# A change to a kernel

A Trainium2 kernel in Tile. Each change is traced through the code before it is run; then its result is given, and at the end why.

## The inputs

From the reference program:

~~~python
kernel_name = 'mk_perceiver_d1_seqx_r2_e246e9'
~~~

The reference program's inputs, by name, type and shape:

~~~text
x: float32 [8, 64, 512]
ctx_1024: float32 [8, 1601, 512]
L0_xattn_Wq: float32 [512, 512]
L0_xattn_bq: float32 [512]
L0_xattn_Wk: float32 [512, 512]
L0_xattn_bk: float32 [512]
L0_xattn_Wv: float32 [512, 512]
L0_xattn_bv: float32 [512]
L0_xattn_Wo: float32 [512, 512]
L0_xattn_bo: float32 [512]
L0_attn_Wk: float32 [512, 64]
L0_attn_Wv: float32 [512, 64]
L0_attn_Wq: float32 [8, 512, 64]
L0_attn_Wp: float32 [512, 512]
L0_attn_bp: float32 [512]
L0_ffn_rW: float32 [512, 8]
L0_ffn_rb: float32 [8]
L0_ffn_W1: float32 [8, 512, 2048]
L0_ffn_b1: float32 [8, 2048]
L0_ffn_W2: float32 [8, 2048, 512]
L0_ffn_b2: float32 [8, 512]
L0_ffn_sW1: float32 [2, 512, 2048]
L0_ffn_sb1: float32 [2, 2048]
L0_ffn_sW2: float32 [2, 2048, 512]
L0_ffn_sb2: float32 [2, 512]
~~~

## The kernel

This version passes the check below.

~~~python
from contextlib import ExitStack
import numpy as np
import concourse.bass as bass
import concourse.tile as tile
from concourse import mybir
from concourse.masks import make_identity
from concourse._compat import with_exitstack
F32 = mybir.dt.float32
U32 = mybir.dt.uint32
AF = mybir.ActivationFunctionType
ALU = mybir.AluOpType
AX = mybir.AxisListType
PSUM = bass.MemoryType.PSUM
P = 128
B, SQ, E = 8, 64, 512
SKV = 1601
NT = B * SQ
NTT = NT // P
NC = E // P
H1, HD1 = 16, 32
NG = H1 // 4
NP1 = H1 // 2
H2, HD2 = 8, 64
NP2 = H2 // 2
NEXP, NSH = 8, 2
HID = 2048
NHC = HID // P
EPS = 1e-5
NEG = -1e30
SEC = 512
CAPS = (256, 192, 160, 144, 128, 128, 128, 128)
OFFS = tuple(sum(CAPS[:k]) for k in range(NEXP))
TOT = sum(CAPS)
NOV = 6
ROWS = -(-(TOT + NOV * P) // P) * P
I32 = mybir.dt.int32
@with_exitstack
def perceiver_kernel(
    ctx: ExitStack,
    tc: tile.TileContext,
    x, ctxT, wqT, wkT, wvT, woT, bq, bk, bv, bo,
    aWk, aWv, aWq, aWp, abp,
    rW, rb, W1, b1, W2, b2, sW1, sb1, sW2, sb2,
    out,
):
    nc = tc.nc
    const = ctx.enter_context(tc.tile_pool(name="const", bufs=1))
    big = ctx.enter_context(tc.tile_pool(name="big", bufs=1))
    lnp = ctx.enter_context(tc.tile_pool(name="lnp", bufs=2))
    ident = const.tile([P, P], F32, name="ident")
    make_identity(nc, ident)
    eps_t = const.tile([P, 1], F32, name="eps_t")
    nc.vector.memset(eps_t, EPS)
    one_t = const.tile([P, 1], F32, name="one_t")
    nc.vector.memset(one_t, 1.0)
    res = big.tile([P, NTT, E], F32, name="res")
    nc.sync.dma_start(out=res, in_=x.rearrange("(tt p) e -> p tt e", p=P))
    def bias_cols(src, n, name):
        t = const.tile([P, n], F32, name=name)
        nc.scalar.dma_start(out=t, in_=src)
        return t
    def bias_row(src, n, name):
        t = const.tile([P, n], F32, name=name)
        nc.scalar.dma_start(out=t, in_=src.partition_broadcast(P))
        return t
    def load_w(pool, src, name):
        t = pool.tile([P, NC, src.shape[1]], F32, name=name)
        nc.scalar.dma_start(out=t, in_=src.rearrange("(c p) f -> p c f", p=P))
        return t
    def layernorm(tt, xn=None):
        st = lnp.tile([P, 6], F32, name="ln_st")
        nc.vector.bn_stats(st, res[:, tt, :])
        mv = lnp.tile([P, 2], F32, name="ln_mv")
        nc.vector.bn_aggr(mv, st)
        rs = lnp.tile([P, 1], F32, name="ln_rs")
        nc.scalar.activation(rs, mv[:, 1:2], AF.Sqrt, bias=eps_t)
        nc.vector.reciprocal(rs, rs)
        if xn is None:
            xn = lnp.tile([P, E], F32, name="ln_xn")
        nc.vector.tensor_scalar(xn, res[:, tt, :], mv[:, 0:1], rs, ALU.subtract, ALU.mult)
        return xn
    def transposed(xnT, tt, xn, pool, tag):
        pt = pool.tile([P, NC, P], F32, tag=tag, name=f"pt_{tag}")
        for c in range(NC):
            nc.tensor.transpose(pt[:, c, :], xn[:, c * P : (c + 1) * P], ident)
        nc.scalar.copy(xnT[:, :, tt * P : (tt + 1) * P], pt)
    with ExitStack() as ph:
        wp = ph.enter_context(tc.tile_pool(name="xw", bufs=1))
        cxp = ph.enter_context(tc.tile_pool(name="cx", bufs=3))
        kvp = ph.enter_context(tc.tile_pool(name="kv", bufs=2))
        atp = ph.enter_context(tc.tile_pool(name="at", bufs=2))
        tmp = ph.enter_context(tc.tile_pool(name="xt", bufs=3))
        accp = ph.enter_context(tc.tile_pool(name="acc", bufs=2))
        ps_kv = ph.enter_context(tc.tile_pool(name="ps_kv", bufs=3, space=PSUM))
        ps_s = ph.enter_context(tc.tile_pool(name="ps_s", bufs=3, space=PSUM))
        ps_o = ph.enter_context(tc.tile_pool(name="ps_o", bufs=1, space=PSUM))
        wk = load_w(wp, wkT, "wk")
        wv = load_w(wp, wvT, "wv")
        bk_t = bias_cols(bk, NC, "bk_t")
        bq_t = bias_cols(bq, NC, "bq_t")
        wq = load_w(wp, wqT, "wq")
        bv_t = bias_cols(bv, NC, "bv_t")
        bo_t = bias_row(bo, E, "bo_t")
        wo = load_w(wp, woT, "wo")
        secs = [(b, s0, min(SEC, SKV - s0)) for b in range(B) for s0 in range(0, SKV, SEC)]
        kv = {}
        attn = {}
        accs = {}
        def chunks(n):
            return [(c, min(P, n - c * P)) for c in range((n + P - 1) // P)]
        def kv_units(i):
            b, s0, n = secs[i]
            cx = cxp.tile([P, NC, SEC], F32, name="cx")
            nc.sync.dma_start(
                out=cx[:, :, :n], in_=ctxT[b, :, s0 : s0 + n].rearrange("(c p) s -> p c s", p=P)
            )
            kT = kvp.tile([P, NG, SEC], F32, name="kT")
            v = kvp.tile([P, SEC // P, NP1, 65], F32, name="v")
            kv[i] = (kT, v)
            def k_unit(g):
                ps = ps_kv.tile([P, SEC], F32, tag="kv", name="ps_k")
                for c in range(NC):
                    nc.tensor.matmul(
                        ps[:, :n], wk[:, c, g * P : (g + 1) * P], cx[:, c, :n],
                        start=c == 0, stop=c == NC - 1,
                    )
                nc.scalar.activation(kT[:, g, :n], ps[:, :n], AF.Identity, bias=bk_t[:, g : g + 1])
            def v_unit(t, w):
                ps = ps_kv.tile([P, E], F32, tag="kv", name="ps_v")
                for c in range(NC):
                    nc.tensor.matmul(
                        ps[:w], cx[:, c, t * P : t * P + w], wv[:, c, :],
                        start=c == 0, stop=c == NC - 1,
                    )
                nc.scalar.copy(v[:w, t, :, 0:64], ps[:w].rearrange("p (h d) -> p h d", d=64))
                nc.gpsimd.memset(v[:w, t, :, 64:65], 1.0)
            units = [lambda g=g: k_unit(g) for g in range(NG)]
            units += [lambda t=t, w=w: v_unit(t, w) for t, w in chunks(n)]
            return units
        qT = wp.tile([P, NG, NT], F32, name="qT")
        qbd = [wp.tile([P, NG, 4 * SQ], F32, name=f"qbd{j}") for j in range(2)]
        for t in qbd:
            nc.gpsimd.memset(t, 0.0)
        def score_units(i):
            b, s0, n = secs[i]
            kT, _ = kv[i]
            q = qbd[b % 2]
            if s0 == 0:
                for j in range(4):
                    nc.gpsimd.tensor_copy(
                        q[32 * j : 32 * j + 32, :, j * SQ : (j + 1) * SQ],
                        qT[32 * j : 32 * j + 32, :, b * SQ : (b + 1) * SQ],
                    )
            at = atp.tile([P, SEC // P, H1 * SQ], F32, name="at")
            attn[i] = at
            def unit(t, w, h):
                ps = ps_s.tile([P, 2, 4 * SQ], F32, tag="s", name="ps_s")
                for g in range(2):
                    nc.tensor.matmul(
                        ps[:w, g, :], kT[:, 2 * h + g, t * P : t * P + w], q[:, 2 * h + g, :],
                        start=True, stop=True,
                    )
                ps2 = ps[:w].rearrange("p g q -> p (g q)")
                neg = tmp.tile([P, 512], F32, name="neg")
                nc.scalar.activation(neg[:w], ps2, AF.Relu, scale=-1.0)
                pos = tmp.tile([P, 512], F32, name="pos")
                nc.scalar.activation(pos[:w], ps2, AF.Relu)
                nc.scalar.activation(neg[:w], neg[:w], AF.Identity, bias=one_t[:w])
                nc.vector.reciprocal(neg[:w], neg[:w])
                nc.gpsimd.tensor_add(at[:w, t, h * 512 : (h + 1) * 512], pos[:w], neg[:w])
            return [lambda t=t, w=w, h=h: unit(t, w, h) for t, w in chunks(n) for h in range(2)]
        tails = []
        def out_units(i):
            b, s0, n = secs[i]
            at, (_, v) = attn.pop(i), kv.pop(i)
            if s0 == 0:
                accs[b] = accp.tile([P, NP1, 65], F32, name="acc_o")
            acc = accs[b]
            cs = chunks(n)
            bank = {}
            def unit(p):
                half = p // 4
                if p % 4 == 0:
                    bank[half] = ps_o.tile([P, 4, 65], F32, tag=f"o{half}", name=f"ps_o{half}")
                ps = bank[half]
                for t, w in cs:
                    nc.tensor.matmul(
                        ps[:, p % 4, :], at[:w, t, p * P : (p + 1) * P], v[:w, t, p, :],
                        start=t == 0, stop=t == cs[-1][0],
                    )
                if p % 4 == 3:
                    dst = acc[:, half * 4 : half * 4 + 4, :]
                    if s0 == 0:
                        nc.vector.tensor_copy(dst, ps)
                    else:
                        nc.vector.tensor_add(dst, ps, dst)
                if p == NP1 - 1 and s0 + n == SKV:
                    tails.append(lambda: finish(b))
            return [lambda p=p: unit(p) for p in range(NP1)]
        ctT = {}
        def finish(b):
            acc = accs.pop(b)
            rec = accp.tile([P, NP1, 1], F32, name="rec")
            nc.vector.reciprocal(rec, acc[:, :, 64:65])
            cn = accp.tile([P, NP1, 64], F32, name="cn")
            nc.vector.tensor_tensor(cn, acc[:, :, 0:64], rec.to_broadcast([P, NP1, 64]), ALU.mult)
            pt = ps_kv.tile([P, NG, P], F32, tag="kv", name="pt_o")
            for g in range(NG):
                nc.tensor.transpose(
                    pt[:, g, :], cn[:, 2 * g : 2 * g + 2, :].rearrange("p a d -> p (a d)"), ident
                )
            if b % 2 == 0:
                ctT[b // 2] = accp.tile([P, NG, P], F32, name="ctT")
            dst = ctT[b // 2]
            for j in range(4):
                r = slice(32 * j, 32 * j + 32)
                c0 = (j % 2) * SQ
                nc.vector.tensor_tensor(
                    dst[r, :, (b % 2) * SQ : (b % 2 + 1) * SQ],
                    pt[r, :, c0 : c0 + SQ],
                    bv_t[r].rearrange("p (g o) -> p g o", o=1).to_broadcast([32, NG, SQ]),
                    ALU.add,
                )
            if b % 2:
                tails.append(lambda: project(b // 2))
        def project(tt):
            c = ctT.pop(tt)
            ps = ps_kv.tile([P, E], F32, tag="kv", name="ps_wo")
            for g in range(NG):
                nc.tensor.matmul(ps, c[:, g, :], wo[:, g, :], start=g == 0, stop=g == NG - 1)
            nc.vector.tensor_add(res[:, tt, :], ps, res[:, tt, :])
        for u in kv_units(0):
            u()
        xnT = big.tile([P, NC, NT], F32, name="xnT")
        for tt in range(NTT):
            transposed(xnT, tt, layernorm(tt), ps_kv, "kv")
            nc.gpsimd.tensor_add(res[:, tt, :], res[:, tt, :], bo_t)
        for g in range(NG):
            ps = ps_kv.tile([P, NT], F32, tag="kv", name="ps_q")
            for c in range(NC):
                nc.tensor.matmul(
                    ps, wq[:, c, g * P : (g + 1) * P], xnT[:, c, :], start=c == 0, stop=c == NC - 1
                )
            nc.vector.tensor_scalar(
                qT[:, g, :], ps, bq_t[:, g : g + 1], float(1.0 / np.sqrt(HD1)), ALU.add, ALU.mult
            )
        for i in range(len(secs) + 2):
            streams = []
            if i + 1 < len(secs):
                streams.append(kv_units(i + 1))
            if i < len(secs):
                streams.append(score_units(i))
            if 0 <= i - 1 < len(secs):
                streams.append(out_units(i - 1))
            ready, tails[:] = list(tails), []
            order = sorted(
                ((k + 0.5) / len(s), n, k) for n, s in enumerate(streams) for k in range(len(s))
            )
            for j, (_, n, k) in enumerate(order):
                streams[n][k]()
                if j == len(order) // 2:
                    for u in ready:
                        u()
                    ready = []
            for u in ready:
                u()
        while tails:
            tails.pop(0)()
    w1p = ctx.enter_context(tc.tile_pool(name="w1", bufs=5))
    w2p = ctx.enter_context(tc.tile_pool(name="w2", bufs=5))
    NQ = 4
    QW = HID // NQ
    def load_quarter(a, bb, e, q):
        w1t = w1p.tile([P, NC, QW], F32, name="w1t")
        nc.sync.dma_start(
            out=w1t,
            in_=a[bass.ds(e, 1), :, q * QW : (q + 1) * QW].rearrange("o (c p) f -> p (o c) f", p=P),
        )
        w2t = w2p.tile([P, QW // P, E], F32, name="w2t")
        nc.sync.dma_start(
            out=w2t,
            in_=bb[bass.ds(e, 1), q * QW : (q + 1) * QW, :].rearrange("o (c p) d -> p (o c) d", p=P),
        )
        return w1t, w2t
    dram = ctx.enter_context(tc.tile_pool(name="slots", bufs=1, space=bass.MemoryType.DRAM))
    xs = dram.tile([ROWS, E], F32, name="xs")
    ys_d = dram.tile([ROWS, E], F32, name="ys_d")
    b1_t = const.tile([P, NSH, NHC], F32, name="b1_t")
    nc.scalar.dma_start(out=b1_t, in_=sb1)
    zero = const.tile([P, E], F32, name="zero")
    nc.gpsimd.memset(zero, 0.0)
    for t in (xs, ys_d):
        nc.gpsimd.dma_start(
            out=t.rearrange("(n p) e -> p n e", p=P),
            in_=zero.rearrange("p (o e) -> p o e", o=1).to_broadcast([P, ROWS // P, E]),
        )
    b2_t = const.tile([NSH + NEXP, E], F32, name="b2_t")
    nc.scalar.dma_start(out=b2_t[0:NSH, :], in_=sb2)
    nc.scalar.dma_start(out=b2_t[NSH:, :], in_=b2)
    rw_t = load_w(const, rW, "rw_t")
    rb_t = bias_row(rb, NEXP, "rb_t")
    with ExitStack() as ph:
        wp = ph.enter_context(tc.tile_pool(name="aw", bufs=1))
        sp = ph.enter_context(tc.tile_pool(name="as", bufs=2))
        ps_a = ph.enter_context(tc.tile_pool(name="ps_a", bufs=4, space=PSUM))
        ps_b = ph.enter_context(tc.tile_pool(name="ps_b", bufs=2, space=PSUM))
        wq = load_w(wp, aWq, "awq")
        wk = load_w(wp, aWk, "awk")
        wv = load_w(wp, aWv, "awv")
        abp_t = bias_row(abp, E, "abp_t")
        wpj = load_w(wp, aWp, "awp")
        ahead = [load_quarter(sW1, sW2, q // NQ, q % NQ) for q in range(5)]
        mask = wp.tile([P, 1, SQ], F32, name="mask")
        nc.gpsimd.memset(mask, 0.0)
        for j in range(2):
            m = mask[j * SQ : (j + 1) * SQ, 0, :]
            nc.gpsimd.affine_select(
                out=m, in_=m, compare_op=ALU.is_ge, fill=NEG, base=0,
                pattern=[[-1, SQ]], channel_multiplier=1,
            )
        xnT = big.tile([P, NC, NT], F32, name="xnT")
        for tt in range(NTT):
            transposed(xnT, tt, layernorm(tt), ps_a, "a")
            nc.gpsimd.tensor_add(res[:, tt, :], res[:, tt, :], abp_t)
        kT = wp.tile([HD2, NT], F32, name="akT")
        ps = ps_a.tile([P, NT], F32, tag="a", name="ps_ak")
        for c in range(NC):
            nc.tensor.matmul(ps[:HD2], wk[:, c, :], xnT[:, c, :], start=c == 0, stop=c == NC - 1)
        nc.vector.tensor_copy(kT, ps[:HD2])
        qh = wp.tile([HD2, B, H2, SQ], F32, name="aqh")
        for f in range(NC):
            ps = ps_a.tile([P, B, SQ], F32, tag="a", name="ps_aq")
            for c in range(NC):
                nc.tensor.matmul(
                    ps.rearrange("p b q -> p (b q)"), wq[:, c, f * P : (f + 1) * P], xnT[:, c, :],
                    start=c == 0, stop=c == NC - 1,
                )
            for j in range(2):
                nc.scalar.mul(
                    qh[:, :, 2 * f + j, :], ps[j * HD2 : (j + 1) * HD2], float(E ** -0.5)
                )
        v = wp.tile([SQ, B, HD2], F32, name="av")
        ps = ps_a.tile([P, B, HD2], F32, tag="a", name="ps_av")
        for b in range(B):
            for c in range(NC):
                nc.tensor.matmul(
                    ps[:SQ, b, :], xnT[:, c, b * SQ : (b + 1) * SQ], wv[:, c, :],
                    start=c == 0, stop=c == NC - 1,
                )
        nc.vector.tensor_copy(v, ps[:SQ])
        oT = wp.tile([P, NP2, NT], F32, name="aoT")
        def scores(tt):
            ps = ps_b.tile([P, 2 * NP2, SQ], F32, tag="b", name="ps_as")
            for bb in range(2):
                b = 2 * tt + bb
                for p in range(NP2):
                    nc.tensor.matmul(
                        ps[:, bb * NP2 + p, :],
                        qh[:, b, 2 * p : 2 * p + 2, :].rearrange("d h q -> d (h q)"),
                        kT[:, b * SQ : (b + 1) * SQ],
                        start=True, stop=True,
                    )
            shape = [P, 2 * NP2, SQ]
            s = sp.tile(shape, F32, name="s")
            nc.vector.tensor_tensor(s, ps, mask.to_broadcast(shape), ALU.add)
            mx = sp.tile([P, 2 * NP2, 1], F32, name="mx")
            nc.vector.tensor_reduce(mx, s, AX.X, ALU.max)
            nc.vector.tensor_tensor(s, s, mx.to_broadcast(shape), ALU.subtract)
            nc.scalar.activation(s, s, AF.Exp)
            sm = sp.tile([P, 2 * NP2, 1], F32, name="sm")
            nc.vector.tensor_reduce(sm, s, AX.X, ALU.add)
            nc.vector.reciprocal(sm, sm)
            nc.vector.tensor_tensor(s, s, sm.to_broadcast(shape), ALU.mult)
            return s
        def values(tt, s):
            for bb in range(2):
                b = 2 * tt + bb
                pt = ps_a.tile([P, NP2, P], F32, tag="a", name="pt_a")
                for p in range(NP2):
                    nc.tensor.transpose(pt[:SQ, p, :], s[:, bb * NP2 + p, :], ident)
                aT = sp.tile([SQ, H2 * SQ], F32, name="aT")
                nc.scalar.copy(aT, pt[:SQ].rearrange("p a r -> p (a r)"))
                po = ps_a.tile([P, NP2, 2, SQ], F32, tag="a", name="po_a")
                nc.tensor.matmul(
                    po[:HD2].rearrange("p a j q -> p (a j q)"), v[:, b, :], aT, start=True, stop=True
                )
                for j in range(2):
                    nc.vector.tensor_copy(
                        oT[j * HD2 : (j + 1) * HD2, :, b * SQ : (b + 1) * SQ], po[:HD2, :, j, :]
                    )
            ps = ps_a.tile([P, E], F32, tag="a", name="ps_ap")
            for p in range(NP2):
                nc.tensor.matmul(
                    ps, oT[:, p, tt * P : (tt + 1) * P], wpj[:, p, :],
                    start=p == 0, stop=p == NP2 - 1,
                )
            nc.vector.tensor_add(res[:, tt, :], ps, res[:, tt, :])
        pending = scores(0)
        for tt in range(NTT):
            nxt = scores(tt + 1) if tt + 1 < NTT else None
            values(tt, pending)
            pending = nxt
    gp = ctx.enter_context(tc.tile_pool(name="gate", bufs=1))
    hp = ctx.enter_context(tc.tile_pool(name="hid", bufs=3))
    xgp = ctx.enter_context(tc.tile_pool(name="xg", bufs=2))
    yp = ctx.enter_context(tc.tile_pool(name="yo", bufs=2))
    b1p = ctx.enter_context(tc.tile_pool(name="b1e", bufs=2))
    gat = ctx.enter_context(tc.tile_pool(name="gat", bufs=4))
    ps_h = ctx.enter_context(tc.tile_pool(name="ps_h", bufs=4, space=PSUM))
    ps_y = ctx.enter_context(tc.tile_pool(name="ps_y", bufs=1, space=PSUM))
    iota = gp.tile([P, NEXP], F32, name="iota")
    nc.gpsimd.iota(
        iota, pattern=[[1, NEXP]], base=0, channel_multiplier=0,
        allow_small_or_imprecise_dtypes=True,
    )
    ones = gp.tile([P, P], F32, name="ones")
    nc.gpsimd.memset(ones, 1.0)
    tri = gp.tile([P, P], F32, name="tri")
    nc.gpsimd.affine_select(
        out=tri, in_=ones, compare_op=ALU.is_gt, fill=0.0, base=0,
        pattern=[[1, P]], channel_multiplier=-1,
    )
    cap_t = gp.tile([P, NEXP], F32, name="cap_t")
    off_t = gp.tile([P, NEXP], F32, name="off_t")
    for k in range(NEXP):
        nc.gpsimd.memset(cap_t[:, k : k + 1], float(CAPS[k]))
        nc.gpsimd.memset(off_t[:, k : k + 1], float(OFFS[k]))
    xnT = big.tile([P, NC, NT], F32, name="xnT")
    xn = big.tile([P, NTT, E], F32, name="xn")
    for tt in range(NTT):
        transposed(xnT, tt, layernorm(tt, xn[:, tt, :]), ps_h, "h")
    NE = NSH + NEXP
    psg = ps_h.tile([P, NTT, NEXP], F32, tag="h", name="ps_g")
    for tt in range(NTT):
        for c in range(NC):
            nc.tensor.matmul(
                psg[:, tt, :], xnT[:, c, tt * P : (tt + 1) * P], rw_t[:, c, :],
                start=c == 0, stop=c == NC - 1,
            )
    gates = gp.tile([P, NTT, NEXP], F32, name="gates")
    nc.vector.tensor_tensor(
        gates, psg, rb_t.rearrange("p (o e) -> p o e", o=1).to_broadcast([P, NTT, NEXP]), ALU.add
    )
    top = gp.tile([P, NTT, 8], F32, name="top")
    idx = gp.tile([P, NTT, 8], U32, name="idx")
    for tt in range(NTT):
        nc.vector.max(top[:, tt, :], gates[:, tt, :])
        nc.vector.max_index(idx[:, tt, :], top[:, tt, :], gates[:, tt, :])
    idxf = gp.tile([P, NTT, 2], F32, name="idxf")
    nc.vector.tensor_copy(idxf, idx[:, :, 0:2])
    picks = gp.tile([P, 3, NTT, NEXP], F32, name="picks")
    iota_b = iota.rearrange("p (o e) -> p o e", o=1).to_broadcast([P, NTT, NEXP])
    for j in range(2):
        nc.vector.tensor_tensor(
            picks[:, j], iota_b, idxf[:, :, j : j + 1].to_broadcast([P, NTT, NEXP]), ALU.is_equal
        )
    nc.vector.tensor_add(picks[:, 2], picks[:, 0], picks[:, 1])
    pr = gp.tile([P, NTT, 2], F32, name="pr")
    wt = gp.tile([P, NTT, NE], F32, name="wt")
    def probabilities():
        nc.vector.tensor_tensor(
            pr, top[:, :, 0:2], top[:, :, 0:1].to_broadcast([P, NTT, 2]), ALU.subtract
        )
        nc.scalar.activation(pr, pr, AF.Exp)
        den = gp.tile([P, NTT, 1], F32, name="den")
        nc.vector.tensor_reduce(den, pr, AX.X, ALU.add)
        nc.vector.reciprocal(den, den)
        nc.vector.tensor_tensor(pr, pr, den.to_broadcast([P, NTT, 2]), ALU.mult)
        nc.vector.memset(wt[:, :, 0:NSH], 1.0 / NSH)
        sel = gp.tile([P, 2, NTT, NEXP], F32, name="sel")
        for j in range(2):
            nc.vector.tensor_tensor(
                sel[:, j], picks[:, j], pr[:, :, j : j + 1].to_broadcast([P, NTT, NEXP]), ALU.mult
            )
        nc.vector.tensor_add(wt[:, :, NSH:], sel[:, 0], sel[:, 1])
    probabilities()
    slot_i = gp.tile([P, 2, NTT], I32, name="slot_i")
    ord_i = gp.tile([P, NEXP], I32, name="ord_i")
    ovx_i = gp.tile([P, NOV + 1], I32, name="ovx_i")
    def row(t, n):
        return t.rearrange("p (o e) -> p o e", o=1).to_broadcast([P, n, NEXP])
    def route():
        both = picks[:, 2].rearrange("p t e -> p (t e)")
        pc = ps_h.tile([P, 2, NTT, NEXP], F32, tag="h", name="ps_c")
        nc.tensor.matmul(pc[:, 0].rearrange("p t e -> p (t e)"), tri, both, start=True, stop=True)
        nc.tensor.matmul(pc[:, 1].rearrange("p t e -> p (t e)"), ones, both, start=True, stop=True)
        before = gp.tile([P, NTT + 1, NEXP], F32, name="before")
        nc.vector.memset(before[:, 0, :], 0.0)
        for tt in range(NTT):
            nc.vector.tensor_add(before[:, tt + 1, :], before[:, tt, :], pc[:, 1, tt, :])
        rank = gp.tile([P, NTT, NEXP], F32, name="rank")
        nc.vector.tensor_add(rank, pc[:, 0], before[:, 0:NTT, :])
        count = before[:, NTT, :]
        key = gp.tile([P, NEXP], F32, name="key")
        nc.vector.scalar_tensor_tensor(key, count, float(NEXP), iota, ALU.mult, ALU.subtract)
        skey = gp.tile([P, 8], F32, name="skey")
        sidx = gp.tile([P, 8], U32, name="sidx")
        nc.vector.max(skey, key)
        nc.vector.max_index(sidx, skey, key)
        nc.vector.tensor_copy(ord_i, sidx)
        ordf = gp.tile([P, NEXP], F32, name="ordf")
        nc.vector.tensor_copy(ordf, sidx)
        shape = [P, NEXP, NEXP]
        place = gp.tile(shape, F32, name="place")
        nc.vector.tensor_tensor(
            place, ordf.rearrange("p (k o) -> p k o", o=1).to_broadcast(shape), row(iota, NEXP),
            ALU.is_equal,
        )
        work = gp.tile(shape, F32, name="work")
        cnt_k = gp.tile([P, NEXP], F32, name="cnt_k")
        nc.vector.tensor_tensor(work, place, row(count, NEXP), ALU.mult)
        nc.vector.tensor_reduce(cnt_k, work, AX.X, ALU.add)
        over = gp.tile([P, NEXP], F32, name="over")
        nc.vector.tensor_tensor(over, cnt_k, cap_t, ALU.subtract)
        nb = gp.tile([P, NEXP], F32, name="nb")
        nc.vector.tensor_single_scalar(nb, over, 0.0, op=ALU.is_gt)
        for m in (P, 2 * P):
            nc.vector.scalar_tensor_tensor(nb, over, float(m), nb, ALU.is_gt, ALU.add)
        upto = gp.tile([P, NEXP + 1], F32, name="upto")
        nc.vector.memset(upto[:, 0:1], 0.0)
        for k in range(NEXP):
            nc.vector.tensor_add(upto[:, k + 1 : k + 2], upto[:, k : k + 1], nb[:, k : k + 1])
        far_k = gp.tile([P, NEXP], F32, name="far_k")
        nc.vector.scalar_tensor_tensor(
            far_k, upto[:, 0:NEXP], float(P), cap_t, ALU.mult, ALU.subtract
        )
        nc.vector.tensor_scalar_add(far_k, far_k, float(TOT))
        by_e = {}
        for name, src in (("cap", cap_t), ("off", off_t), ("far", far_k)):
            nc.vector.tensor_tensor(
                work, place, src.rearrange("p (k o) -> p k o", o=1).to_broadcast(shape), ALU.mult
            )
            by_e[name] = gp.tile([P, NEXP], F32, name=f"{name}_e")
            nc.vector.tensor_reduce(
                by_e[name], work.rearrange("p k e -> p e k"), AX.X, ALU.add
            )
        near = gp.tile([P, NTT, NEXP], F32, name="near")
        nc.vector.tensor_tensor(near, rank, row(by_e["cap"], NTT), ALU.is_lt)
        nc.vector.tensor_sub(by_e["off"], by_e["off"], by_e["far"])
        nc.vector.tensor_tensor(near, near, row(by_e["off"], NTT), ALU.mult)
        nc.vector.tensor_tensor(rank, rank, row(by_e["far"], NTT), ALU.add)
        nc.vector.tensor_add(rank, rank, near)
        slot = gp.tile([P, 2, NTT, NEXP], F32, name="slot")
        for j in range(2):
            nc.vector.tensor_mul(slot[:, j], picks[:, j], rank)
        slot_f = gp.tile([P, 2, NTT], F32, name="slot_f")
        nc.vector.tensor_reduce(slot_f, slot, AX.X, ALU.add)
        nc.vector.tensor_copy(slot_i, slot_f)
        ovx = gp.tile([P, NOV + 1], F32, name="ovx")
        for j in range(NOV):
            nc.vector.tensor_single_scalar(nb, upto[:, 0:NEXP], float(j), op=ALU.is_le)
            nc.vector.scalar_tensor_tensor(
                over, upto[:, 1 : NEXP + 1], float(j), nb, ALU.is_gt, ALU.mult
            )
            nc.vector.tensor_mul(over, over, ordf)
            nc.vector.tensor_reduce(ovx[:, j : j + 1], over, AX.X, ALU.add)
        nc.vector.tensor_copy(ovx[:, NOV : NOV + 1], upto[:, NEXP : NEXP + 1])
        nc.vector.tensor_copy(ovx_i, ovx)
        for tt in range(NTT):
            for j in range(2):
                nc.gpsimd.indirect_dma_start(
                    out=xs[:, :],
                    out_offset=bass.IndirectOffsetOnAxis(ap=slot_i[:, j, tt : tt + 1], axis=0),
                    in_=xn[:, tt, :], in_offset=None,
                )
    def add_biases():
        pw = ps_h.tile([P, NTT, P], F32, tag="h", name="ps_wt")
        for tt in range(NTT):
            nc.tensor.transpose(pw[:NE, tt, :], wt[:, tt, :], ident)
        wT = gp.tile([NE, NTT, P], F32, name="wT")
        nc.vector.tensor_copy(wT, pw[:NE])
        for tt in range(NTT):
            ps = ps_h.tile([P, E], F32, tag="h", name="ps_b2")
            nc.tensor.matmul(ps, wT[:, tt, :], b2_t, start=True, stop=True)
            nc.vector.tensor_add(res[:, tt, :], ps, res[:, tt, :])
    outT = out.rearrange("(tt p) e -> tt p e", p=P)
    banks = [0]
    def bank(shape):
        t = ps_y.tile([P, E], F32, tag=f"y{banks[0] % 4}", name="y")
        banks[0] += 1
        n = int(np.prod(shape[1:]))
        t = t[:, :n]
        return t if len(shape) == 2 else t.rearrange("p (a b) -> p a b", a=shape[1])
    class Shared:
        def __init__(self, e):
            self.e = e
            self.w = {}
        def weights(self, q):
            if q not in self.w:
                k = self.e * NQ + q
                self.w[q] = ahead[k] if k < len(ahead) else load_quarter(sW1, sW2, self.e, q)
            return self.w[q]
        n = NT
        x = xnT
        def start(self):
            pass
        def bias(self, hc):
            return b1_t[:, self.e, hc : hc + 1]
        def second(self, hc, hT):
            if hc == 0:
                self.y = [bank([P, E]) for _ in range(NTT)]
            w2t = self.w[hc // (NHC // NQ)][1]
            for tt in range(NTT):
                nc.tensor.matmul(
                    self.y[tt], hT[:, tt * P : (tt + 1) * P], w2t[:, hc % (NHC // NQ), :],
                    start=hc == 0, stop=hc == NHC - 1,
                )
                if hc == NHC - 1:
                    nc.vector.scalar_tensor_tensor(
                        res[:, tt, :], self.y[tt], 1.0 / NSH, res[:, tt, :], ALU.mult, ALU.add
                    )
                    if self.e == NSH - 1:
                        nc.sync.dma_start(out=outT[tt], in_=res[:, tt, :])
    class Routed:
        def __init__(self, e, r0, n):
            self.e, self.r0, self.n = e, r0, n
            self.w = {}
            self.parts = [(s, min(P, n - s)) for s in range(0, n, P)]
            self.whole = n % P == 0
            self.b1e = None
        def weights(self, q):
            if self.b1e is None:
                if callable(self.e):
                    self.e = self.e()
                self.b1e = b1p.tile([P, 1, NHC], F32, name="b1e")
                nc.sync.dma_start(out=self.b1e, in_=b1[:, bass.ds(self.e, 1), :])
            if q not in self.w:
                self.w[q] = load_quarter(W1, W2, self.e, q)
            return self.w[q]
        def rows(self, t, s, w):
            return t[self.r0 + s : self.r0 + s + w, :] if isinstance(self.r0, int) else \
                t[bass.ds(self.r0 + s, w), :]
        def start(self):
            self.x = xgp.tile([P, NC, CAPS[0]], F32, name="xgT")
            for s, w in self.parts:
                xg = xgp.tile([P, E], F32, name="xg")
                nc.scalar.dma_start(out=xg[:w], in_=self.rows(xs, s, w))
                pt = ps_h.tile([P, NC, P], F32, tag="h", name="pt_x")
                for c in range(NC):
                    nc.tensor.transpose(pt[:, c, :w], xg[:w, c * P : (c + 1) * P], ident[:w, :w])
                nc.vector.tensor_copy(self.x[:, :, s : s + w], pt[:, :, :w])
            self.x = self.x[:, :, : self.n]
        def bias(self, hc):
            return self.b1e[:, 0, hc : hc + 1]
        def second(self, hc, hT):
            first, last = hc == 0, hc == NHC - 1
            w2t = self.w[hc // (NHC // NQ)][1][:, hc % (NHC // NQ), :]
            if self.whole:
                if first:
                    self.y = [bank([P, E]) for _ in self.parts]
                for y, (s, w) in zip(self.y, self.parts):
                    nc.tensor.matmul(y, hT[:, s : s + w], w2t, start=first, stop=last)
                if last:
                    for y, (s, w) in zip(self.y, self.parts):
                        yo = yp.tile([P, E], F32, name="yo")
                        nc.vector.tensor_copy(yo, y)
                        nc.scalar.dma_start(out=self.rows(ys_d, s, w), in_=yo)
                return
            if first:
                self.y = [bank([P, 2, self.n]) for _ in range(2)]
            for d in range(NC):
                nc.tensor.matmul(
                    self.y[d // 2][:, d % 2, :], w2t[:, d * P : (d + 1) * P], hT[:, : self.n],
                    start=first and d % 2 == 0, stop=last, skip_group_check=True,
                )
            if last:
                self.yT = yp.tile([P, NC, CAPS[1]], F32, name="yT")
                for h in range(2):
                    nc.vector.tensor_copy(self.yT[:, 2 * h : 2 * h + 2, : self.n], self.y[h])
                later.append(self.turn)
        def turn(self):
            for s, w in self.parts:
                pt = ps_h.tile([P, NC, P], F32, tag="h", name="pt_y")
                for d in range(NC):
                    nc.tensor.transpose(pt[:w, d, :], self.yT[:, d, s : s + w], ident)
                yo = yp.tile([P, E], F32, name="yo")
                nc.vector.tensor_copy(yo[:w], pt[:w].rearrange("p c d -> p (c d)"))
                nc.scalar.dma_start(out=self.rows(ys_d, s, w), in_=yo[:w])
    later = []
    def run(blocks, at=None):
        pending = None
        for n, blk in enumerate(blocks):
            for hc in range(NHC):
                w1t = blk.weights(hc // (NHC // NQ))[0]
                if hc == 0 and n == 0:
                    blk.start()
                f = (hc % (NHC // NQ)) * P
                ph = ps_h.tile([P, NT], F32, tag="h", name="ps_h")
                for c in range(NC):
                    nc.tensor.matmul(
                        ph[:, : blk.n], w1t[:, c, f : f + P], blk.x[:, c, :],
                        start=c == 0, stop=c == NC - 1,
                    )
                hT = hp.tile([P, NT], F32, name="hT")
                nc.scalar.activation(hT[:, : blk.n], ph[:, : blk.n], AF.Gelu, bias=blk.bias(hc))
                if pending is not None:
                    pending[0].second(*pending[1:])
                pending = (blk, hc, hT)
                if at and (n, hc) in at:
                    at[n, hc]()
                if hc == 3:
                    while later:
                        later.pop(0)()
                if hc == NHC - 3 and n + 1 < len(blocks):
                    blocks[n + 1].start()
        pending[0].second(*pending[1:])
        while later:
            later.pop(0)()
    def expert_in(t, k):
        return lambda: nc.values_load(
            t[0:1, k : k + 1], engines=[mybir.EngineType.SP], min_val=0, max_val=NEXP - 1,
            skip_runtime_bounds_check_because="an index that max_index gave among eight",
        )
    def combine():
        for tt in range(NTT):
            for j in range(2):
                g = gat.tile([P, E], F32, name="g")
                nc.gpsimd.indirect_dma_start(
                    out=g, out_offset=None, in_=ys_d[:, :],
                    in_offset=bass.IndirectOffsetOnAxis(ap=slot_i[:, j, tt : tt + 1], axis=0),
                )
                nc.vector.scalar_tensor_tensor(
                    res[:, tt, :], g, pr[:, tt, j : j + 1], res[:, tt, :], ALU.mult, ALU.add
                )
    run(
        [Shared(0)] + [Routed(expert_in(ord_i, k), OFFS[k], CAPS[k]) for k in range(NEXP)],
        at={(0, 3): route, (0, NHC // 2): add_biases},
    )
    n_over = nc.values_load(
        ovx_i[0:1, NOV : NOV + 1], min_val=0, max_val=NOV,
        skip_runtime_bounds_check_because="no routing of 512 tokens needs more blocks",
    )
    for j in range(NOV):
        with tc.If(n_over > j):
            run([Routed(expert_in(ovx_i, j), TOT + j * P, P)])
    run([Shared(1)], at={(0, 1): combine})
def kernel(**inputs):
    import concourse.bacc as bacc
    from concourse.bass_utils import run_bass_kernel_spmd
    a = {k: np.asarray(v) for k, v in inputs.items()}
    def cols(v):
        w = v.reshape(v.shape[:-1] + (-1, P))
        return np.moveaxis(w, -1, 0)
    arrays = {
        "x": a["x"].reshape(NT, E),
        "ctxT": a["ctx_1024"].transpose(0, 2, 1),
        "wqT": a["L0_xattn_Wq"].T,
        "wkT": a["L0_xattn_Wk"].T,
        "wvT": a["L0_xattn_Wv"].T,
        "woT": a["L0_xattn_Wo"].T,
        "bq": cols(a["L0_xattn_bq"]),
        "bk": cols(a["L0_xattn_bk"]),
        "bv": cols(a["L0_xattn_bv"]),
        "bo": a["L0_xattn_bo"],
        "aWk": a["L0_attn_Wk"],
        "aWv": a["L0_attn_Wv"],
        "aWq": a["L0_attn_Wq"].transpose(1, 0, 2).reshape(E, H2 * HD2),
        "aWp": a["L0_attn_Wp"],
        "abp": a["L0_attn_bp"],
        "rW": a["L0_ffn_rW"],
        "rb": a["L0_ffn_rb"],
        "W1": a["L0_ffn_W1"],
        "b1": cols(a["L0_ffn_b1"]),
        "W2": a["L0_ffn_W2"],
        "b2": a["L0_ffn_b2"],
        "sW1": a["L0_ffn_sW1"],
        "sb1": cols(a["L0_ffn_sb1"]),
        "sW2": a["L0_ffn_sW2"],
        "sb2": a["L0_ffn_sb2"],
    }
    nc = bacc.Bacc("TRN2", target_bir_lowering=False, num_devices=1)
    feed, args = {}, []
    for name, v in arrays.items():
        v = np.ascontiguousarray(v)
        feed[f"in_{name}_dram"] = v
        args.append(
            nc.dram_tensor(
                f"in_{name}_dram", v.shape, mybir.dt.from_np(v.dtype), kind="ExternalInput"
            ).ap()
        )
    args.append(nc.dram_tensor("out_dram", (NT, E), F32, kind="ExternalOutput").ap())
    with tile.TileContext(nc) as tc:
        perceiver_kernel(tc, *args)
    r = run_bass_kernel_spmd(nc, [feed], core_ids=[0])
    return r.results[0]["out_dram"].reshape(B, SQ, E)
~~~

## The check

Each version is built for the chip and then run in the instruction-level simulator with its race detector on. The run must end, and the outputs must be finite and agree with the reference within bounds. A version can fail by a data race, a semaphore race, a deadlock, NaN or inf, wrong values, a read of memory that it has not written, or a refusal by the build. The simulator fills memory that was never written with NaN and refuses most reads of bytes that still belong to an earlier tile. Tile gives a tile its slot at its first write; tiles of one tag take their slots in the order in which the code first writes them, while other ready work may be reordered; a deadlock over slots is found when the kernel is built.

## Change 1, to the kernel above

~~~diff
--- before.py
+++ after.py
@@ -708,7 +708,7 @@
             later.pop(0)()
     def expert_in(t, k):
         return lambda: nc.values_load(
-            t[0:1, k : k + 1], engines=[mybir.EngineType.SP], min_val=0, max_val=NEXP - 1,
+            t[0:1, bass.ds(k, 1)], engines=[mybir.EngineType.SP], min_val=0, max_val=NEXP - 1,
             skip_runtime_bounds_check_because="an index that max_index gave among eight",
         )
     def combine():
@@ -730,9 +730,8 @@
         ovx_i[0:1, NOV : NOV + 1], min_val=0, max_val=NOV,
         skip_runtime_bounds_check_because="no routing of 512 tokens needs more blocks",
     )
-    for j in range(NOV):
-        with tc.If(n_over > j):
-            run([Routed(expert_in(ovx_i, j), TOT + j * P, P)])
+    with tc.For_i(0, n_over) as j:
+        run([Routed(expert_in(ovx_i, j), TOT + j * P, P)])
     run([Shared(1)], at={(0, 1): combine})
 def kernel(**inputs):
     import concourse.bacc as bacc
~~~

### Trace

1. The diff, hunk by hunk.
- Hunk 1: `expert_in` slices `t[0:1, bass.ds(k, 1)]` in place of `t[0:1, k : k + 1]`. It touches `ord_i` (static k = 0..7) and `ovx_i` (k is now the loop value j). The load stays on `engines=[mybir.EngineType.SP]`.
- Hunk 2: six `tc.If` blocks become one `tc.For_i(0, n_over)` whose body is traced once. `r0 = TOT + j * P` becomes a register expression. It touches `xs`, `ys_d`, SBUF tags `b1e`, `w1t`, `w2t`, `xgT`, `xg`, `hT`, `yo`, PSUM tags `h` and `y0..y3`, and the counter `banks[0]`.

2. Static callers. With an int k, `bass.ds(k, 1)` names column k of `ord_i`, the same element as before. `route` writes it by `nc.vector.tensor_copy(ord_i, sidx)` at `(0, 3)` of the first `run`, before any `Routed.weights` call is traced.

3. Loop bound. `n_over` is loaded with no `engines` argument, from `ovx_i[0:1, NOV : NOV + 1]`, which holds `upto[:, NEXP]`. The old blocks ran for every j with `n_over > j`, that is j = 0..n_over-1, and the loop covers the same range. The call omits the step argument; the signature of `For_i` is not printed. For `n_over = 0` the old code ran no block, and the lowering of an empty loop is not printed either.

4. Would a stray trip at `n_over = 0` corrupt the result? Trip j = 0 reads `ovx[:, 0]`, a sum of `over * ordf` with every `over` zero, so expert 0. It reads `xs` rows 1264..1391, zero-filled by the `gpsimd.dma_start` from `zero`, and writes finite values to the same rows of `ys_d`. With no overflow every token has `near = 1`, so its slot is `off + rank < TOT`, and `combine` never gathers those rows. The output would be unchanged.

5. Row indices. TOT = 256+192+160+144+4·128 = 1264. ROWS = ceil((1264+768)/128)·128 = ceil(15.875)·128 = 2048.
- j = 0: rows 1264..1391.
- j = 3: rows 1648..1775.
- j = 5: rows 1904..2031, below 2048.
`rows` branches on `isinstance(self.r0, int)`, so the register case takes `t[bass.ds(self.r0 + s, w), :]` with s = 0, w = 128. These rows match `far_k = upto·128 - cap + TOT`. The column `bass.ds(j, 1)` is at most column 5 of the 7 columns (0..6) of `ovx_i`, all written by `nc.vector.tensor_copy(ovx_i, ovx)`.

6. Are the register-addressed operands legal? The `xs` load and the `ys_d` store are `nc.scalar.dma_start` with a register offset on the DRAM side; the SBUF sides `xg[:w]` and `yo` stay static, at 128 partitions. No cast, accumulate or transpose is asked, the features that the Trainium skill, "DMA: Bandwidth & Descriptors", ties to one descriptor generator. The offset needs j on ScalarE, and j is the loop's own value. The expert index `self.e` exists only on SP, and its users (`b1e` and both `load_quarter` DMAs) are all `nc.sync.dma_start`. The new form is a `values_load` from SBUF at a register column, an int32 element step that keeps 4-byte alignment. Whether the builder accepts that form is not printed.

7. Slots inside the body. Each tile is created, written and last read within one trip.
- `w1t` and `w2t`: 4 quarters each against `bufs=5`.
- `b1e`: one tile against 2. `xgT`, `xg` and `yo`: one each against 2.
- `hT`: `bufs=3`; tile hc is read by `second` during hc+1, so two are live.
- `h`: 4 slots, each freed by the Gelu or the copy.
Do the `ahead` tiles hold a slot across the loop? `ahead[4]` is quarter 0 of `Shared(1)` (k = 1·4+0 = 4 < 5), live until the last `run`. That leaves 4 slots per tag, exactly the 4 quarters of a trip, and each is released after its last matmul without waiting on anything past the loop.

8. PSUM accumulation. `n = P` gives `whole = True` and one `bank([P, E])`. The counter before the loop is 4 (Shared 0) + 2 (256) + 2·3 (192, 160, 144) + 4 = 16, so the body uses `y0` on every trip. `start=first` at hc = 0 clears the bank's written-bits, so trip j+1 overwrites instead of adding to trip j. `Shared(1)` now takes y1, y2, y3, y0, four distinct tags; formerly 22 gave y2, y3, y0, y1.

9. Order across trips and after the loop. Trip j+1 rewrites `y0`, `yo` and the weight slots only after the default back edge, a drain and an all-engine barrier. Trips write disjoint `ys_d` rows. `combine` gathers from `ys_d[:, :]`, the whole tile that the loop's store writes, so Tile records a read-after-write on that tile, with waits that it generates. `later` stays empty, because the `whole` branch returns before `later.append`, and `pending[0].second` is flushed inside the body.

10. Weighing. Indices, expert choice and slot counts reproduce the six `If` blocks, the banks differ without harm, and no step found a fault. The open points are the builder's handling of the register-indexed `values_load` and of the two-argument `For_i`; a refusal there would come first, at build, but no printed line shows one. The riskiest new access is the ScalarE store to `ys_d` at `TOT + j * P`, bounded by `max_val=NOV` (last row 2031 of 2048) and ordered before the gather of `ys_d[:, :]`. The version is expected to pass.

Verdict before the run: it passes the check (chance of passing: 66 in 100).

### Result

The version passed the check. It also gave the right result on a Trainium2 chip.

## Why change 1 passed

A near version deadlocked:

~~~text
DeadlockException: Deadlock detected!
Tile w1t_7524 (needed by I-7518, BassTileConditionalBlock from kernel.py::733) is waiting for a slot of tag 'w1t' (without tag= or offset=, a tile's tag is its name) of pool 'w1' (bufs=5); only 1 of that tag's slots is held (by w1t_5150), but this control-flow block can't start until as many are free as its body uses.
If the tiles on a line above must be live at the same time, raise bufs= for their tag or give some of them another tag.
  line 784, in kernel: with tile.TileContext(nc) as tc:
~~~

From that version to this one:

~~~diff
--- before.py
+++ after.py
@@ -709,5 +709,5 @@
     def expert_in(t, k):
         return lambda: nc.values_load(
-            t[0:1, k : k + 1], engines=[mybir.EngineType.SP], min_val=0, max_val=NEXP - 1,
+            t[0:1, bass.ds(k, 1)], engines=[mybir.EngineType.SP], min_val=0, max_val=NEXP - 1,
             skip_runtime_bounds_check_because="an index that max_index gave among eight",
         )
@@ -731,9 +731,6 @@
         skip_runtime_bounds_check_because="no routing of 512 tokens needs more blocks",
     )
-    with tc.If(n_over > 0):
-        run([Routed(expert_in(ovx_i, 0), TOT, P)])
-        for j in range(1, NOV):
-            with tc.If(n_over > j):
-                run([Routed(expert_in(ovx_i, j), TOT + j * P, P)])
+    with tc.For_i(0, n_over) as j:
+        run([Routed(expert_in(ovx_i, j), TOT + j * P, P)])
     run([Shared(1)], at={(0, 1): combine})
 def kernel(**inputs):
~~~

The tight spot is the `w1t` tag. `w1p` has `bufs=5`, and `ahead = [load_quarter(sW1, sW2, q // NQ, q % NQ) for q in range(5)]` leaves its fifth quarter live until `run([Shared(1)], ...)`, so 4 slots are free at the overflow stage. The deciding rule comes from the message: a control-flow block cannot start until as many slots are free as its body uses. The body under `with tc.For_i(0, n_over) as j:` holds one `Routed` block, `NQ = 4` quarters, exactly the 4 free slots; `w2t` counts the same. The six separate `tc.If` blocks of the original kernel also held one `Routed` block each.

The near version put the other five `tc.If` blocks inside `with tc.If(n_over > 0):`. That body traces 6·4 = 24 `w1t` tiles; the message shows that 4 free slots did not let it start, so it needed all 5. The one held slot, `w1t_5150`, is likely that fifth `ahead` quarter, whose reader `Shared(1)` comes after the block, so it is never released in time. Tile found this while building, so no program reached a chip.

Indices hold as well: `TOT + j * P` ends at row 2031 of `ROWS` = 2048, `start=first` restarts `y0` on each trip, and the default back edge drains between trips.

The trace in hindsight. The forecast was right. Step 7 decided it: `ahead[4]` holds one slot, and the 4 left match the 4 quarters of a trip. It argued from release order inside the trip; the message's rule makes that equality a requirement with no spare slot. Steps 3, 6 and 10 rested on unprinted builder behaviour: the pass settles that the two-argument `For_i` and the register-column `values_load` build. No run shows the value of `n_over`, so whether the loop ran empty, once or several times is not shown.

To carry over. When code is regrouped under `tc.If` or `tc.For_i`, find each tag with a slot held by a tile that is read after the block, and count the tiles of that tag in the whole body, nested blocks included, against `bufs` minus the held slots. A tag with no held slot may have more tiles than `bufs`, as `hT` does with 16 tiles on 3 slots.
